# A change to a kernel

A Trainium2 kernel in raw Bass. Each change is traced through the code before it is run; then its result is given, and at the end why.

## The inputs

From the reference program:

~~~python
kernel_name = 'mk_seq_preln_d1_jaxref_r4_8f208d'
~~~

The reference program's inputs, by name, type and shape:

~~~text
L0_attn_x: float32 [2, 2048, 256]
L0_attn_W: float32 [256, 1024]
L0_attn_b: float32 [1024]
L0_attn_input_bias: float32 [256]
L0_attn_scale: float32 [256]
L0_ffn_ln_gamma: float32 [256]
L0_ffn_ln_beta: float32 [256]
L0_ffn_fc1_q: int32 [256, 1024]
L0_ffn_fc1_scales: float32 [2, 1024]
L0_ffn_fc1_bias: float32 [1024]
L0_ffn_fc2_q: int32 [1024, 256]
L0_ffn_fc2_scales: float32 [8, 256]
L0_ffn_fc2_bias: float32 [256]
~~~

## The kernel

This version passes the check below. Parts that the changes do not touch are left out, as marked.

~~~python
from contextlib import ExitStack
import concourse.bass as bass
from concourse import mybir
F32 = mybir.dt.float32
F32R = mybir.dt.float32r
I32 = mybir.dt.int32
ALU = mybir.AluOpType
ACT = mybir.ActivationFunctionType
P = 128
SEQS, STEPS, D = 2, 2048, 256
GATES, F = 4 * D, 1024
T = 512
TT = T // P
CHUNKS = SEQS * STEPS // T
KD = D // P
KF = F // P
GJ = GATES // P
CAP = 10.0
EPS_N, EPS_RMS, EPS_LN = 1e-6, 1e-8, 1e-5
ZERO_POINT = 128.0
GATE_ORDER = [0, 1, 2, 3, 6, 7, 4, 5]
I_TILES, F_TILES, Z_TILES, O_TILES = (0, 1), (2, 3), (4, 5), (6, 7)
COL_B, COL_IB, COL_GAMMA, COL_BETA, COL_B1 = 0, GJ, GJ + KD, GJ + 2 * KD, GJ + 3 * KD
COLS = COL_B1 + KF
XBUFS = 5
YBUFS = 4
def at(c, per, k):
    return per * c + k
def exists(c):
    return 0 <= c < CHUNKS
def layer(nc, x, w_gates, cols, scale_row, fc1_q, fc1_scales, fc2_q, fc2_scales, b2_row, out):
    x_view = x.rearrange("s (c t p) d -> s c p t d", t=TT, p=P)
    out_view = out.rearrange("s (c t p) d -> s c p t d", t=TT, p=P)
    with ExitStack() as ctx:
        def sb(name, shape, dt=F32):
            return ctx.enter_context(nc.sbuf_tensor(name, shape, dt))
        def ps(name, shape):
            return ctx.enter_context(nc.psum_tensor(name, shape, F32))
        def sem(name):
            return ctx.enter_context(nc.semaphore(name))
# ... lines 41 to 58 left out
        b2_bc = sb("b2_bc", [P, D])
        rows = sb("rows", [P, XBUFS, TT, D])
# ... lines 61 to 67 left out
        y_hi = sb("y_hi", [P, KF, T], F32R)
        y_lo = sb("y_lo", [P, KF, T], F32R)
        rec = [sb(f"rec{s}", [P, 3, KD, T]) for s in range(2)]
        f_gate = sb("f_gate", [P, 2, KD, T])
        o_gate = sb("o_gate", [P, 2, KD, T])
# ... lines 73 to 90 left out
        mm_ps = ps("mm_ps", [P, 4, T])
        z_ps = ps("z_ps", [P, 2, 2, D])
        t_ps = ps("t_ps", [P, 2, T])
        def z_bank(u):
            return z_ps[:, u].rearrange("p n d -> p (n d)")
        def gate_bank(c, j):
            if c == 1 and j in Z_TILES:
                return z_bank(j - Z_TILES[0])
            return mm_ps[:, (j + 2) % 4 if c == 2 or (c == 1 and j in O_TILES) else j % 4]
        def fc1_bank(c, j):
            if c == 0 and j in (4, 5):
                return z_bank(j - 4)
            return mm_ps[:, j % 4 if c > 0 or j >= 6 else (j + 2) % 4]
        def xt(c):
            return [y_hi[:, 0:KD], y_lo[:, 0:KD]] if c == 1 else [xt_hi[:], xt_lo[:]]
        ident_ready, half_ready = sem("ident_ready"), sem("half_ready")
        wg_in = [sem(f"wg_in{k}") for k in range(KD)]
        q1_in, q2_in, s1_in, s2_in, col_in, row_in, b2_in = (sem(n) for n in (
            "q1_in", "q2_in", "s1_in", "s2_in", "col_in", "row_in", "b2_in"))
        bias_ready, b2_halved, carry_zeroed = sem("bias_ready"), sem("b2_halved"), sem("carry_zeroed")
        wg_split_hi, wg_split_lo = sem("wg_split_hi"), sem("wg_split_lo")
        w1_scaled, w1_rounded, w1_ready = sem("w1_scaled"), sem("w1_rounded"), sem("w1_ready")
        w2_scaled, w2_rounded, w2_ready = (sem(n) for n in ("w2_scaled", "w2_rounded", "w2_ready"))
        beta_w1, b1_ready = sem("beta_w1"), sem("b1_ready")
        x_half_landed = sem("x_half_landed")
        x_landed = [sem(f"x_landed{b}") for b in range(XBUFS)]
        out_landed = [sem(f"out_landed{u}") for u in range(2)]
        ln1_stat, ln1_r, xn_done = sem("ln1_stat"), sem("ln1_r"), sem("xn_done")
        xt_ready, xt_hi_done, xt_lo_done = sem("xt_ready"), sem("xt_hi_done"), sem("xt_lo_done")
        pre_done, gate_done = sem("pre_done"), sem("gate_done")
        i_ready, iz_ready = sem("i_ready"), sem("iz_ready")
        max_done, den_done, num_done, carried = (sem(n) for n in ("max_done", "den_done", "num_done", "carried"))
        denom_ready, recip_done = sem("denom_ready"), sem("recip_done")
        oc_ready = sem("oc_ready")
        newton_done, h_done, ht_ready = sem("newton_done"), sem("h_done"), sem("ht_ready")
# ... lines 126 to 128 left out
        base_r, base_done = sem("base_r"), sem("base_done")
# ... lines 130 to 132 left out
        fc2_done, final_done = sem("fc2_done"), sem("final_done")
        block = ctx.enter_context(nc.Block())
        @block.sync
        def _(sp):
            def load_x(c):
                if c >= XBUFS:
                    for u in range(2):
                        sp.wait_ge(out_landed[u], at(c - XBUFS, 16, 16))
                sp.dma_start(rows[:, c % XBUFS], x_view[c % SEQS, c // SEQS]).then_inc(x_landed[c % XBUFS], 16)
            sp.dma_start(rows[:, 0, 0:2], x_view[0, 0, :, 0:2]).then_inc(x_half_landed, 16)
            sp.dma_start(wg_raw[:, 0], w_gates[0:P, :]).then_inc(wg_in[0], 16)
            sp.dma_start(col[:], cols).then_inc(col_in, 16)
            load_x(1)
            load_x(2)
            sp.dma_start(q1[:], fc1_q.rearrange("(k p) f -> p k f", p=P)).then_inc(q1_in, 16)
            sp.dma_start(s1[:], fc1_scales.partition_broadcast(P)).then_inc(s1_in, 16)
            sp.dma_start(scale_bc[:], scale_row.partition_broadcast(P)).then_inc(row_in, 16)
            sp.dma_start(q2[:], fc2_q.rearrange("(k p) f -> p k f", p=P)).then_inc(q2_in, 16)
            sp.wait_ge(wg_split_lo, KD)
            sp.dma_start(s2, fc2_scales.partition_broadcast(P)).then_inc(s2_in, 16)
            sp.dma_start(b2_bc[:], b2_row.partition_broadcast(P)).then_inc(b2_in, 16)
            load_x(3)
            load_x(4)
            for c in range(CHUNKS):
                for u in range(2):
                    sp.wait_ge(final_done, at(c, 2, u + 1))
                    sp.dma_start(out_view[c % SEQS, c // SEQS, :, 2 * u:2 * u + 2],
                                 rows[:, c % XBUFS, 2 * u:2 * u + 2]).then_inc(out_landed[u], 16)
                if exists(c + XBUFS):
                    load_x(c + XBUFS)
            for u in range(2):
                sp.wait_ge(out_landed[u], 16 * CHUNKS)
        @block.tensor
        def _(pe):
            def three_passes(dst, w_pair, w_at, a_pair, a_at, start, stop):
                (wh, wl), (ah, al) = w_pair, a_pair
                pe.matmul(dst, wh[w_at], ah[a_at], start=start, stop=False)
                pe.matmul(dst, wh[w_at], al[a_at], start=False, stop=False)
                return pe.matmul(dst, wl[w_at], ah[a_at], start=False, stop=stop)
            def gates(c, tiles):
                x_hi, x_lo = xt(c)
                for j in tiles:
                    if c == 1 and j in Z_TILES:
                        pass
                    elif c == 1 and j in O_TILES:
                        pe.wait_ge(gate_done, at(1, 8, j - 5))
                    elif j >= 4:
                        pe.wait_ge(gate_done, at(c, 8, j - 3))
                    elif c == 3 and j < 2:
                        pe.wait_ge(silu_done, at(0, 8, j + 3))
                    elif c >= 3:
                        pe.wait_ge(silu_done, at(c - 3, 8, j + 5))
                    elif c == 2 and j < 2:
                        pe.wait_ge(gate_done, at(1, 8, j + 3))
                    elif c >= 1:
                        pe.wait_ge(gate_done, at(c - 1, 8, j + 5))
                    dst = gate_bank(c, j)
                    f = slice(GATE_ORDER[j] * P, GATE_ORDER[j] * P + P)
                    if j > 0:
                        for k in range(KD):
                            ins = three_passes(dst, (wg_hi, wg_lo), (slice(None), k, f), (x_hi, x_lo),
                                               (slice(None), k), k == 0, k == KD - 1)
                        ins.then_inc(pre_done, 1)
                        continue
                    for k in range(KD):
                        pe.wait_ge(xt_hi_done, at(c, 2, k + 1))
                        if c == 0:
                            pe.wait_ge(wg_split_lo, k + 1)
                        pe.matmul(dst, wg_hi[:, k, f], x_hi[:, k], start=(k == 0), stop=False)
                        pe.matmul(dst, wg_lo[:, k, f], x_hi[:, k], start=False, stop=False)
                    for k in range(KD):
                        pe.wait_ge(xt_lo_done, at(c, 2, k + 1))
                        ins = pe.matmul(dst, wg_hi[:, k, f], x_lo[:, k], start=False, stop=(k == KD - 1))
                    ins.then_inc(pre_done, 1)
            def fc1(c, tiles):
                for j in tiles:
                    if c == 0 and j in (4, 5):
                        pe.wait_ge(b1_ready, 1)
                    elif c == 0 and j >= 6:
                        pe.wait_ge(silu_done, at(0, 8, j - 5))
                    elif j >= 4:
                        pe.wait_ge(silu_done, at(c, 8, j - 3))
                    elif exists(c + 2):
                        pe.wait_ge(gate_done, at(c + 2, 8, j + 5))
                    else:
                        pe.wait_ge(silu_done, at(c - 1, 8, j + 5))
                    dst = fc1_bank(c, j)
                    f = slice(j * P, j * P + P)
                    if j > 0:
                        for k in range(KD):
                            ins = three_passes(dst, (w1_hi, w1_lo), (slice(None), k, f), (gt_hi, gt_lo),
                                               (slice(None), k), k == 0, k == KD - 1)
                        ins.then_inc(fc1_done, 1)
                        continue
                    for k in range(KD):
                        pe.wait_ge(gt_hi_done, at(c, 2, k + 1))
                        if c == 0 and k == 0:
                            pe.wait_ge(w1_ready, 1)
                        pe.matmul(dst, w1_hi[:, k, f], gt_hi[:, k], start=(k == 0), stop=False)
                        pe.matmul(dst, w1_lo[:, k, f], gt_hi[:, k], start=False, stop=False)
                    for k in range(KD):
                        pe.wait_ge(gt_lo_done, at(c, 2, k + 1))
                        ins = pe.matmul(dst, w1_hi[:, k, f], gt_lo[:, k], start=False, stop=(k == KD - 1))
                    ins.then_inc(fc1_done, 1)
            def fc2(c, tiles):
                for n in tiles:
                    u = n // 2
                    if n % 2 == 0:
                        if c >= 1:
                            pe.wait_ge(final_done, at(c - 1, 2, u + 1))
                        elif n == 0:
                            pe.wait_ge(silu_done, at(0, 8, 6))
                            pe.wait_ge(w2_ready, 1)
                    for k in range(KF):
                        if n == 0:
                            pe.wait_ge(y_lo_done, at(c, 8, k + 1))
                        ins = three_passes(z_ps[:, u, n % 2], (y_hi, y_lo), (slice(None), k, slice(n * P, n * P + P)),
                                           (w2_hi, w2_lo), (slice(None), k), k == 0, k == KF - 1)
                    if n % 2:
                        ins.then_inc(fc2_done, 1)
            def fc2_both(c, half):
                for k in range(KF):
                    for u in range(2):
                        if half == 0 and k == 0:
                            pe.wait_ge(final_done, at(c - 1, 2, u + 1))
                        if half == 0 and u == 0:
                            pe.wait_ge(y_lo_done, at(c, 8, k + 1))
                        n = 2 * u + half
                        ins = three_passes(z_ps[:, u, half], (y_hi, y_lo), (slice(None), k, slice(n * P, n * P + P)),
                                           (w2_hi, w2_lo), (slice(None), k), k == 0, k == KF - 1)
                        if half and k == KF - 1:
                            ins.then_inc(fc2_done, 1)
            def x_turned(c):
                pe.wait_ge(xn_done, at(c, 4, 4))
                for k in range(KD):
                    if c in (1, 2):
                        pe.wait_ge(xt_lo_done, at(c - 1, 2, k + 1))
                    elif c >= 3:
                        pe.wait_ge(gt_lo_done, at(c - 3, 2, k + 1))
                    for n in range(TT):
                        ins = pe.transpose(t_ps[:, k, n * P:(n + 1) * P], xn[:, n, k * P:(k + 1) * P], ident[:])
                    ins.then_inc(xt_ready, 1)
            def g_turned(c):
                pe.wait_ge(g_done, at(c, 4, 4))
                for k in range(KD):
                    pe.wait_ge(hs_done, at(c, 4, 2 * k + 2))
                    for n in range(TT):
                        ins = pe.transpose(t_ps[:, k, n * P:(n + 1) * P], g[:, n, k * P:(k + 1) * P], ident[:])
                    ins.then_inc(gt_ready, 1)
            def h_turned(c):
                pe.wait_ge(h_done, at(c, 1, 1))
                for u in range(2):
                    if exists(c + 2):
                        pe.wait_ge(xt_lo_done, at(c + 2, 2, u + 1))
                    else:
                        pe.wait_ge(gt_lo_done, at(c - 1, 2, u + 1))
                    for n in range(2):
                        for k in range(KD):
                            to = (2 * n + k) * P
                            tok = (2 * u + n) * P
                            ins = pe.transpose(t_ps[:, u, to:to + P], rec[c % 2][:, 0, k, tok:tok + P], ident[:])
                    ins.then_inc(ht_ready, 1)
            def shifted_bias():
                pe.wait_ge(w1_scaled, 1)
                pe.wait_ge(gate_done, at(1, 8, 6))
                for j in range(KF):
                    for k in range(KD):
                        ins = pe.matmul(z_ps[:, 0, 0, j:j + 1], w1_f[:, k, j * P:(j + 1) * P],
                                        col[:, COL_BETA + k:COL_BETA + k + 1], start=(k == 0), stop=(k == KD - 1))
                ins.then_inc(beta_w1, 1)
            pe.wait_ge(ident_ready, 2)
            for n in range(TT):
                pe.wait_ge(xn_done, n + 1)
                for k in range(KD):
                    ins = pe.transpose(t_ps[:, k, n * P:(n + 1) * P], xn[:, n, k * P:(k + 1) * P], ident[:])
                    if n == TT - 1:
                        ins.then_inc(xt_ready, 1)
            gates(0, range(0, 5))
            x_turned(1)
# ... lines 312 to 319 left out
            g_turned(0)
            fc1(0, range(0, 6))
            x_turned(3)
            fc1(0, range(6, KF))
            gates(3, range(0, 2))
            h_turned(1)
            gates(3, range(2, GJ))
            fc2(0, range(0, 3))
            g_turned(1)
            fc2(0, range(3, TT))
            fc1(1, range(0, 2))
            x_turned(4)
            fc1(1, range(2, 6))
            h_turned(2)
            fc1(1, range(6, KF))
            for t in range(4, CHUNKS - 1):
                gates(t, range(GJ))
                g_turned(t - 2)
                fc2(t - 3, range(0, 2))
                x_turned(t + 1)
                fc2(t - 3, range(2, TT))
                h_turned(t - 1)
                fc1(t - 2, range(KF))
            gates(7, range(GJ))
            g_turned(5)
            fc2(4, range(TT))
            h_turned(6)
# ... lines 347 to 359 left out
        def _(act):
            def gates(c, tiles):
                s = c % 2
                for j in tiles:
                    if c >= 2 and j == 0:
                        act.wait_ge(h_done, at(c - 2, 1, 1))
                    act.wait_ge(pre_done, at(c, 8, j + 1))
                    bias, tile = gate_bias[:, j:j + 1], gate_bank(c, j)
                    if j in I_TILES:
                        ins = act.activation(rec[s][:, 1, j], tile, ACT.Tanh, bias=bias, scale=1.0 / CAP)
                    elif j in F_TILES:
                        ins = act.activation(f_gate[:, s, j - 2], tile, ACT.Sigmoid, bias=bias, scale=-1.0)
                    elif j in Z_TILES:
                        ins = act.activation(rec[s][:, 2, j - 4], tile, ACT.Tanh, bias=bias)
                    else:
                        ins = act.activation(o_gate[:, s, j - 6], tile, ACT.Sigmoid, bias=bias)
                    ins.then_inc(gate_done, 1)
            def exp_i(c):
                act.wait_ge(gate_done, at(c, 8, 2))
                act.activation(rec[c % 2][:, 1], rec[c % 2][:, 1], ACT.Exp, scale=CAP).then_inc(i_ready, 1)
            def reciprocal(c):
                r = rec[c % 2][:, 1]
                act.wait_ge(denom_ready, at(c, 1, 1))
                act.activation(r, rec[c % 2][:, 0], ACT.Ln).then_inc(recip_done, 1)
                act.wait_ge(recip_done, at(c, 2, 1))
                act.activation(r, r, ACT.Exp, scale=-1.0).then_inc(recip_done, 1)
            def x_normalised(c):
                act.wait_ge(ln1_r, at(c, 2, 2))
                act.wait_ge(xt_ready, at(c - 1, 2, 2))
                for n in range(TT):
                    act.activation(xn[:, n], rows[:, c % XBUFS, n], ACT.Identity, bias=nr1[:, c % 2, n:n + 1],
                                   scale=r1[:, c % 2, n:n + 1]).then_inc(xn_done, 1)
            def x_high(c):
                if c == 2:
                    act.wait_ge(pre_done, at(0, 8, 8))
                elif c >= 3:
                    act.wait_ge(pre_done, at(c - 1, 8, 8))
                for k in range(KD):
                    act.wait_ge(xt_ready, at(c, 2, k + 1))
                    act.activation(xt(c)[0][:, k], t_ps[:, k], ACT.Copy).then_inc(xt_hi_done, 1)
            def g_high(c):
                for k in range(KD):
                    act.wait_ge(gt_ready, at(c, 2, k + 1))
                    act.activation(gt_hi[:, k], t_ps[:, k], ACT.Copy,
                                   scale=col[:, COL_GAMMA + k:COL_GAMMA + k + 1]).then_inc(gt_hi_done, 1)
            def square_sums(c):
                for n in range(TT):
                    if n % 2 == 0:
                        act.wait_ge(ht_ready, at(c, 2, n // 2 + 1))
                    act.activation(g[:, n], t_ps[:, n // 2, n % 2 * D:n % 2 * D + D], ACT.Square,
                                   accum_out=sumsq[:, c % 2, n:n + 1]).then_inc(sq_done, 1)
            def g_normalised(c):
                act.wait_ge(ln2_r, at(c, 2, 2))
                for n in range(TT):
                    act.activation(g[:, n], rows[:, c % XBUFS, n], ACT.Identity, bias=nr2[:, 1, n:n + 1],
                                   scale=r2[:, 1, n:n + 1]).then_inc(g_done, 1)
            def silu_alone(c, tiles):
                for j in tiles:
                    act.wait_ge(fc1_done, at(c, 8, j + 1))
                    if c >= 1 or j >= YBUFS:
                        act.wait_ge(y_lo_done, at(c, 8, j + 1 - YBUFS))
                    act.activation(y[:, j % YBUFS], fc1_bank(c, j), ACT.Silu, bias=b1_all[:, j:j + 1]
                                   ).then_inc(silu_done, 1)
            def silu(c, tiles):
                for j in tiles:
                    act.wait_ge(fc1_done, at(c, 8, j + 1))
                    if c >= 1 or j >= YBUFS:
                        act.wait_ge(y_lo_done, at(c, 8, j + 1 - YBUFS))
                    act.activation(y[:, j % YBUFS], fc1_bank(c, j), ACT.Silu, bias=b1_all[:, j:j + 1]
                                   ).then_inc(silu_done, 1)
                    act.wait_ge(silu_done, at(c, 8, j + 1))
                    act.activation(y_hi[:, j], y[:, j % YBUFS], ACT.Copy).then_inc(y_hi_done, 1)
            act.dma_start(rows[:, 0, 2:TT], x_view[0, 0, :, 2:TT]).then_inc(x_landed[0], 16)
            act.dma_start(wg_raw[:, 1], w_gates[P:2 * P, :]).then_inc(wg_in[1], 16)
            act.preload_act_table_set("sigmoid_and_others")
# ... lines 435 to 477 left out
            act.wait_ge(w2_scaled, 1)
            act.activation(w2_hi[:], w2_f, ACT.Copy).then_inc(w2_rounded, 1)
            gates(3, range(4, GJ))
            act.preload_act_table_set("natural_log_exp_and_others")
            exp_i(3)
            g_normalised(1)
            x_normalised(4)
            g_high(1)
            reciprocal(2)
            act.preload_act_table_set("silu_and_others")
            silu(1, range(0, 2))
            x_high(4)
            silu(1, range(2, 6))
            square_sums(2)
            silu(1, range(6, KF))
            act.preload_act_table_set("sigmoid_and_others")
            for t in range(4, CHUNKS - 1):
                gates(t, range(0, 7))
                x_normalised(t + 1)
                gates(t, range(7, GJ))
                g_high(t - 2)
                act.preload_act_table_set("natural_log_exp_and_others")
                reciprocal(t - 1)
                exp_i(t)
                x_high(t + 1)
                act.preload_act_table_set("silu_and_others")
                square_sums(t - 1)
# ... lines 505 to 525 left out
        def _(dve):
            def ln1_sums(c):
                b = c % XBUFS
                if c == 0:
                    dve.wait_ge(x_half_landed, 16)
                else:
                    dve.wait_ge(x_landed[b], at(c // XBUFS, 16, 16))
                for n in range(TT):
                    if c == 0 and n == 2:
                        dve.wait_ge(x_landed[0], 16)
                    dve.bn_stats(bn1[:, n], rows[:, b, n]).then_inc(ln1_stat, 1)
            def ln1_means(c):
                s = c % 2
                dve.wait_ge(ln1_stat, at(c, 10, TT))
                for n in range(TT):
                    dve.bn_aggr(mv1[:, n], bn1[:, n]).then_inc(ln1_stat, 1)
                dve.wait_ge(ln1_stat, at(c, 10, 2 * TT))
                if c >= 2:
                    dve.wait_ge(ln1_r, at(c - 2, 2, 2))
                dve.tensor_scalar(ve1[:, s], mv1[:, :, 1], EPS_LN, None, ALU.add).then_inc(ln1_stat, 1)
                dve.tensor_scalar(nm1[:, s], mv1[:, :, 0], -1.0, None, ALU.mult).then_inc(ln1_stat, 1)
            def ln1(c):
                ln1_sums(c)
                ln1_means(c)
            def x_normalised(c):
                dve.wait_ge(ln1_r, at(c, 2, 2))
                if c >= 1:
                    dve.wait_ge(xt_ready, at(c - 1, 2, 2))
                for n in range(TT):
                    dve.tensor_scalar(xn[:, n], rows[:, c % XBUFS, n], r1[:, c % 2, n:n + 1], nr1[:, c % 2, n:n + 1],
                                      ALU.mult, ALU.add).then_inc(xn_done, 1)
            def x_low(c):
                for k in range(KD):
                    dve.wait_ge(xt_hi_done, at(c, 2, k + 1))
                    dve.tensor_tensor(xt(c)[1][:, k], t_ps[:, k], xt(c)[0][:, k].bitcast(F32), ALU.subtract
                                      ).then_inc(xt_lo_done, 1)
            def g_low(c):
                for k in range(KD):
                    dve.wait_ge(gt_hi_done, at(c, 2, k + 1))
                    dve.scalar_tensor_tensor(out=gt_lo[:, k], in0=t_ps[:, k],
                                             scalar=col[:, COL_GAMMA + k:COL_GAMMA + k + 1],
                                             in1=gt_hi[:, k].bitcast(F32), op0=ALU.mult, op1=ALU.subtract
                                             ).then_inc(gt_lo_done, 1)
            def maximum(c, blocks):
                s = c % 2
                dve.wait_ge(i_ready, at(c, 1, 1))
                dve.wait_ge(gate_done, at(c, 8, 4))
                if c >= 2:
                    dve.wait_ge(ht_ready, at(c - 2, 2, 2))
                    dve.wait_ge(carried, at(c - 2, 2, 2))
                else:
                    dve.wait_ge(carry_zeroed, 2)
                for k in blocks:
                    dve.tensor_tensor_scan(rec[s][:, 0, k], f_gate[:, s, k], rec[s][:, 1, k], carry[:, s, 0, k:k + 1],
                                           ALU.mult, ALU.max).then_inc(max_done, 1)
            def denominators(c, blocks):
                s = c % 2
                dve.wait_ge(iz_ready, at(c, 1, 1))
                for k in blocks:
                    dve.tensor_tensor_scan(rec[s][:, 1, k], f_gate[:, s, k], rec[s][:, 1, k], carry[:, s, 1, k:k + 1],
                                           ALU.mult, ALU.add).then_inc(den_done, 1)
            def divisor(c):
                s = c % 2
                dve.wait_ge(max_done, at(c, 2, 2))
                dve.wait_ge(den_done, at(c, 2, 2))
                dve.tensor_copy(carry[:, s, 0:2], rec[s][:, 0:2, :, T - 1]).then_inc(carried, 1)
                dve.wait_ge(carried, at(c, 2, 1))
                dve.scalar_tensor_tensor(out=rec[s][:, 0], in0=rec[s][:, 0], scalar=EPS_N, in1=rec[s][:, 1],
                                         op0=ALU.mult, op1=ALU.add).then_inc(denom_ready, 1)
            def numerators(c):
                s = c % 2
                for k in range(KD):
                    dve.tensor_tensor_scan(rec[s][:, 2, k], f_gate[:, s, k], rec[s][:, 2, k], carry[:, s, 2, k:k + 1],
                                           ALU.mult, ALU.add).then_inc(num_done, 1)
                dve.wait_ge(num_done, at(c, 2, 2))
                dve.tensor_copy(carry[:, s, 2], rec[s][:, 2, :, T - 1]).then_inc(carried, 1)
            def input_times_z(c):
                r = rec[c % 2]
                dve.wait_ge(i_ready, at(c, 1, 1))
                dve.wait_ge(gate_done, at(c, 8, 6))
                dve.tensor_tensor(r[:, 2], r[:, 2], r[:, 1], ALU.mult).then_inc(iz_ready, 1)
            def o_times_c(c):
                oc = rec[c % 2][:, 2]
                dve.wait_ge(carried, at(c, 2, 2))
                dve.wait_ge(gate_done, at(c, 8, 8))
                dve.tensor_tensor(oc, oc, o_gate[:, c % 2], ALU.mult).then_inc(oc_ready, 1)
            def newton(c):
                d = rec[c % 2][:, 0]
                dve.wait_ge(recip_done, at(c, 2, 2))
                dve.tensor_tensor(d, d, rec[c % 2][:, 1], ALU.mult).then_inc(newton_done, 1)
            def refined(c):
                v = rec[c % 2][:, 1]
                dve.wait_ge(newton_done, at(c, 2, 1))
                dve.scalar_tensor_tensor(out=v, in0=rec[c % 2][:, 0], scalar=2.0, in1=v, op0=ALU.subtract,
                                         op1=ALU.mult, reverse0=True).then_inc(newton_done, 1)
            def h(c):
                dve.wait_ge(newton_done, at(c, 2, 2))
                dve.wait_ge(oc_ready, at(c, 1, 1))
                dve.tensor_tensor(rec[c % 2][:, 0], rec[c % 2][:, 1], rec[c % 2][:, 2], ALU.mult).then_inc(h_done, 1)
            def mean_square(c):
                dve.wait_ge(sq_done, at(c, 4, 4))
                dve.tensor_scalar(meansq[:, c % 2], sumsq[:, c % 2], 1.0 / D, EPS_RMS, ALU.mult, ALU.add
                                  ).then_inc(ms_ready, 1)
            def h_scaled(c):
                dve.wait_ge(rrms_ready, at(c, 1, 1))
                for n in range(TT):
                    dve.scalar_tensor_tensor(out=g[:, n], in0=t_ps[:, n // 2, n % 2 * D:n % 2 * D + D],
                                             scalar=rrms[:, c % 2, n:n + 1], in1=scale_bc[:],
                                             op0=ALU.mult, op1=ALU.mult).then_inc(hs_done, 1)
            def residual(c):
                b = c % XBUFS
                dve.wait_ge(hs_done, at(c, 4, 4))
                dve.wait_ge(xn_done, at(c, 4, 4))
                dve.tensor_tensor(rows[:, b], rows[:, b], g[:], ALU.add).then_inc(x1_done, 1)
            def ln2_sums(c):
                dve.wait_ge(x1_done, at(c, 1, 1))
                for n in range(TT):
                    dve.bn_stats(bn2[:, n], rows[:, c % XBUFS, n]).then_inc(ln2_stat, 1)
            def ln2(c):
                s = c % 2
                dve.wait_ge(ln2_stat, at(c, 11, TT))
                for n in range(TT):
                    dve.bn_aggr(mv2[:, n], bn2[:, n]).then_inc(ln2_stat, 1)
                dve.wait_ge(ln2_stat, at(c, 11, 2 * TT))
                if c >= 2:
                    dve.wait_ge(base_r, at(c - 2, 3, 3))
                dve.tensor_scalar(ve2[:, s, 1], mv2[:, :, 1], 1.0 + EPS_LN, EPS_LN * EPS_LN, ALU.mult, ALU.add
                                  ).then_inc(ln2_stat, 1)
                dve.tensor_scalar(nm2[:, s], mv2[:, :, 0], -1.0, None, ALU.mult).then_inc(ln2_stat, 1)
                dve.tensor_scalar(ve2[:, s, 0], mv2[:, :, 1], EPS_LN, None, ALU.add).then_inc(ln2_stat, 1)
            def y_high(c, j):
                dve.wait_ge(silu_done, at(c, 8, j + 1))
                dve.tensor_copy(y_hi[:, j], y[:, j % YBUFS]).then_inc(y_hi_done, 1)
            def y_low(c, tiles):
                for j in tiles:
                    dve.wait_ge(y_hi_done, at(c, 8, j + 1))
                    dve.tensor_tensor(y_lo[:, j], y[:, j % YBUFS], y_hi[:, j].bitcast(F32), ALU.subtract
                                      ).then_inc(y_lo_done, 1)
            def final(c, u):
                b = c % XBUFS
                dve.wait_ge(fc2_done, at(c, 2, u + 1))
                dve.wait_ge(base_done, at(c, 5, 5))
                dve.scalar_tensor_tensor(out=rows[:, b, 2 * u:2 * u + 2], in0=z_ps[:, u], scalar=0.5,
                                         in1=rows[:, b, 2 * u:2 * u + 2], op0=ALU.mult, op1=ALU.add
                                         ).then_inc(final_done, 1)
            dve.memset(minus_half[:], -0.5).then_inc(half_ready, 1)
            dve.memset(carry[:, :, 0], 1.0).then_inc(carry_zeroed, 1)
            dve.memset(carry[:, :, 1:3], 0.0).then_inc(carry_zeroed, 1)
            ln1(0)
            x_normalised(0)
            for k in range(KD):
# ... lines 677 to 681 left out
            dve.scalar_tensor_tensor(out=gate_bias[:, 0:2], in0=col[:, 0:2], scalar=1.0,
                                     in1=col[:, COL_IB:COL_IB + KD], op0=ALU.mult, op1=ALU.add).then_inc(bias_ready, 1)
            dve.tensor_scalar(gate_bias[:, 2:4], col[:, 2:4], -1.0, None, ALU.mult)
            dve.tensor_copy(gate_bias[:, 4:6], col[:, 6:8])
            dve.tensor_copy(gate_bias[:, 6:8], col[:, 4:6]).then_inc(bias_ready, 1)
            dve.wait_ge(bias_ready, 2)
            dve.tensor_scalar(gate_bias[:, 0:2], gate_bias[:, 0:2], 1.0 / CAP, None, ALU.mult).then_inc(bias_ready, 1)
            ln1(1)
            ln1(2)
# ... lines 691 to 693 left out
            dve.scalar_tensor_tensor(out=w1_f, in0=q1[:], scalar=-ZERO_POINT, in1=s1[:],
                                     op0=ALU.add, op1=ALU.mult).then_inc(w1_scaled, 1)
            dve.wait_ge(w1_scaled, 1)
            dve.tensor_copy(w1_hi[:, 0], w1_f[:, 0]).then_inc(w1_rounded, 1)
# ... lines 698 to 735 left out
            dve.scalar_tensor_tensor(out=w2_f, in0=q2[:], scalar=-ZERO_POINT, in1=s2,
                                     op0=ALU.add, op1=ALU.mult).then_inc(w2_scaled, 1)
            y_low(0, range(2, 4))
            for j in range(4, KF):
# ... lines 740 to 750 left out
            maximum(2, range(KD))
            denominators(2, range(KD))
            divisor(2)
            numerators(2)
            g_low(1)
            newton(2)
            o_times_c(2)
            refined(2)
            y_low(1, range(0, 1))
            h(2)
            y_low(1, range(1, 2))
            x_low(4)
            final(0, 0)
            final(0, 1)
            y_low(1, range(2, 4))
            maximum(3, range(KD))
            y_low(1, range(4, 5))
            mean_square(2)
            y_low(1, range(5, 6))
            h_scaled(2)
            residual(2)
            ln2_sums(2)
            ln2(2)
            for t in range(4, CHUNKS - 1):
                y_low(t - 3, range(6, KF))
                ln1(t + 1)
                denominators(t - 1, range(KD))
                divisor(t - 1)
                numerators(t - 1)
                g_low(t - 2)
                newton(t - 1)
                refined(t - 1)
                final(t - 3, 0)
                h(t - 1)
                x_low(t + 1)
                maximum(t, range(KD))
                final(t - 3, 1)
                mean_square(t - 1)
                y_low(t - 2, range(0, 1))
                h_scaled(t - 1)
                y_low(t - 2, range(1, 2))
                residual(t - 1)
                y_low(t - 2, range(2, 3))
                ln2_sums(t - 1)
                y_low(t - 2, range(3, 4))
                ln2(t - 1)
                y_low(t - 2, range(4, 6))
            y_low(4, range(6, KF))
            denominators(6, range(KD))
            divisor(6)
            numerators(6)
            o_times_c(6)
            newton(6)
            refined(6)
            h(6)
            g_low(5)
            input_times_z(7)
            maximum(7, range(KD))
            final(4, 0)
            denominators(7, range(KD))
            divisor(7)
            final(4, 1)
            mean_square(6)
            y_low(5, range(0, 1))
            h_scaled(6)
            y_low(5, range(1, 2))
            residual(6)
            y_low(5, range(2, 3))
            ln2_sums(6)
            y_low(5, range(3, 4))
            ln2(6)
            y_low(5, range(4, KF))
            numerators(7)
            o_times_c(7)
            newton(7)
            g_low(6)
            refined(7)
            h(7)
            final(5, 0)
            final(5, 1)
            mean_square(7)
            y_low(6, range(0, 1))
            h_scaled(7)
            y_low(6, range(1, 2))
            residual(7)
            y_low(6, range(2, 3))
            ln2_sums(7)
            y_low(6, range(3, 4))
            ln2(7)
            y_low(6, range(4, KF))
            g_low(7)
            final(6, 0)
            final(6, 1)
            y_low(7, range(KF))
            final(7, 0)
            final(7, 1)
        @block.gpsimd
        def _(pool):
            def ln1_root(c):
                s = c % 2
                pool.wait_ge(ln1_stat, at(c, 10, 10))
                if c >= 2:
                    pool.wait_ge(xn_done, at(c - 2, 4, 4))
                pool.tensor_tensor(r1[:, s], ve1[:, s], minus_half[:], ALU.pow).then_inc(ln1_r, 1)
                pool.wait_ge(ln1_r, at(c, 2, 1))
                pool.tensor_tensor(nr1[:, s], nm1[:, s], r1[:, s], ALU.mult).then_inc(ln1_r, 1)
            def input_times_z(c):
                r = rec[c % 2]
                pool.wait_ge(i_ready, at(c, 1, 1))
                pool.wait_ge(gate_done, at(c, 8, 6))
                pool.tensor_tensor(r[:, 2], r[:, 2], r[:, 1], ALU.mult).then_inc(iz_ready, 1)
            def o_times_c(c):
                oc = rec[c % 2][:, 2]
                pool.wait_ge(carried, at(c, 2, 2))
                pool.wait_ge(gate_done, at(c, 8, 8))
                pool.tensor_tensor(oc, oc, o_gate[:, c % 2], ALU.mult).then_inc(oc_ready, 1)
            def rms_root(c):
                pool.wait_ge(ms_ready, at(c, 1, 1))
                pool.tensor_tensor(rrms[:, c % 2], meansq[:, c % 2], minus_half[:], ALU.pow).then_inc(rrms_ready, 1)
            def ln2_root(c):
                s = c % 2
                pool.wait_ge(ln2_stat, at(c, 11, 11))
                if c >= 1:
                    pool.wait_ge(g_done, at(c - 1, 4, 4))
                pool.tensor_tensor(r2[:, 1], ve2[:, s, 1], minus_half[:], ALU.pow).then_inc(ln2_r, 1)
                pool.wait_ge(ln2_r, at(c, 2, 1))
                pool.tensor_tensor(nr2[:, 1], nm2[:, s], r2[:, 1], ALU.mult).then_inc(ln2_r, 1)
            def g_normalised(c):
                pool.wait_ge(ln2_r, at(c, 2, 2))
                for n in range(TT):
                    pool.tensor_scalar(g[:, n], rows[:, c % XBUFS, n], r2[:, 1, n:n + 1], nr2[:, 1, n:n + 1],
                                       ALU.mult, ALU.add).then_inc(g_done, 1)
            def base(c):
                s, b = c % 2, c % XBUFS
                pool.wait_ge(ln2_stat, at(c, 11, 11))
                if c >= 1:
                    pool.wait_ge(base_done, at(c - 1, 5, 4))
                pool.tensor_tensor(r2[:, 0], ve2[:, s, 0], minus_half[:], ALU.pow).then_inc(base_r, 1)
                pool.wait_ge(base_r, at(c, 3, 1))
                pool.tensor_tensor(nr2[:, 0], nm2[:, s], r2[:, 0], ALU.mult).then_inc(base_r, 1)
                pool.tensor_scalar(up2[:], r2[:, 0], 1.0, None, ALU.add).then_inc(base_r, 1)
                pool.wait_ge(base_r, at(c, 3, 3))
                pool.wait_ge(g_done, at(c, 4, 4))
                for n in range(TT):
                    pool.tensor_scalar(rows[:, b, n], rows[:, b, n], up2[:, n:n + 1], nr2[:, 0, n:n + 1],
                                       ALU.mult, ALU.add).then_inc(base_done, 1)
            def base_bias(c):
                b = c % XBUFS
                pool.wait_ge(base_done, at(c, 5, 4))
                pool.tensor_tensor(rows[:, b], rows[:, b], b2_bc[:].unsqueeze(1).to_broadcast([P, TT, D]), ALU.add
                                   ).then_inc(base_done, 1)
            pool.memset(ident[:], 0.0).then_inc(ident_ready, 1)
            pool.wait_ge(ident_ready, 1)
            pool.affine_select(out=ident[:], in_=ident[:], compare_op=ALU.not_equal, fill=1.0, base=0,
                               pattern=[[-1, P]], channel_multiplier=1).then_inc(ident_ready, 1)
            pool.wait_ge(half_ready, 1)
            ln1_root(0)
            ln1_root(1)
            ln1_root(2)
            input_times_z(0)
            pool.wait_ge(b2_in, 16)
            pool.tensor_scalar(b2_bc[:], b2_bc[:], 0.5, 0.0, ALU.mult, ALU.add).then_inc(b2_halved, 1)
            rms_root(0)
            pool.wait_ge(x1_done, at(0, 1, 1))
            input_times_z(1)
            ln2_root(0)
            ln1_root(3)
            rms_root(1)
            ln1_root(4)
            ln2_root(1)
            base(0)
            pool.wait_ge(b2_halved, 1)
            base_bias(0)
            pool.wait_ge(h_done, at(2, 1, 1))
            input_times_z(3)
            rms_root(2)
            ln2_root(2)
            g_normalised(2)
            ln1_root(5)
            base(1)
            base_bias(1)
            o_times_c(3)
            pool.wait_ge(h_done, at(3, 1, 1))
            input_times_z(4)
            rms_root(3)
            base(2)
            base_bias(2)
            ln2_root(3)
            g_normalised(3)
            for t in range(5, CHUNKS - 1):
                ln1_root(t + 1)
                base(t - 2)
                o_times_c(t - 1)
                base_bias(t - 2)
                pool.wait_ge(h_done, at(t - 1, 1, 1))
                input_times_z(t)
                rms_root(t - 1)
                ln2_root(t - 1)
                g_normalised(t - 1)
            base(5)
            base_bias(5)
            rms_root(6)
            ln2_root(6)
            pool.wait_ge(h_done, at(7, 1, 1))
            base(6)
            base_bias(6)
            rms_root(7)
            ln2_root(7)
            g_normalised(7)
            base(7)
            base_bias(7)
def kernel(L0_attn_x, L0_attn_W, L0_attn_b, L0_attn_input_bias, L0_attn_scale, L0_ffn_ln_gamma, L0_ffn_ln_beta,
           L0_ffn_fc1_q, L0_ffn_fc1_scales, L0_ffn_fc1_bias, L0_ffn_fc2_q, L0_ffn_fc2_scales, L0_ffn_fc2_bias):
    import numpy as np
    import concourse.bacc as bacc
    from concourse.bass_utils import run_bass_kernel_spmd
    def by_partition(v):
        return np.asarray(v).reshape(-1, P).T
    arrays = {
        "x": np.asarray(L0_attn_x),
        "w_gates": np.asarray(L0_attn_W),
        "cols": np.ascontiguousarray(np.concatenate([by_partition(v) for v in (
            L0_attn_b, L0_attn_input_bias, L0_ffn_ln_gamma, L0_ffn_ln_beta, L0_ffn_fc1_bias)], axis=1)),
        "scale_row": np.asarray(L0_attn_scale),
        "fc1_q": np.asarray(L0_ffn_fc1_q),
        "fc1_scales": np.asarray(L0_ffn_fc1_scales),
        "fc2_q": np.asarray(L0_ffn_fc2_q),
        "fc2_scales": np.asarray(L0_ffn_fc2_scales),
        "b2_row": np.asarray(L0_ffn_fc2_bias),
    }
    nc = bacc.Bacc("TRN2", target_bir_lowering=False, num_devices=1)
    args = [nc.dram_tensor(n, a.shape, mybir.dt.from_np(a.dtype), kind="ExternalInput").ap() for n, a in arrays.items()]
    out = nc.dram_tensor("out", (SEQS, STEPS, D), F32, kind="ExternalOutput").ap()
    layer(nc, *args, out)
    r = run_bass_kernel_spmd(nc, [arrays], core_ids=[0])
    return r.results[0]["out"]
~~~

## The check

Each version is built for the chip and then run in the instruction-level simulator with its race detector on. The run must end, and the outputs must be finite and agree with the reference within bounds. A version can fail by a data race, a semaphore race, a deadlock, NaN or inf, wrong values, a read of memory that it has not written, or a refusal by the build. The simulator fills memory that was never written with NaN and refuses most reads of bytes that still belong to an earlier tile. The race detector takes semaphore waits and drains, with what follows from them, as order. Queue order serves between TensorE's matmuls and transposes, except in the row-tile case below; on another engine it does not order a compute instruction's write after an earlier compute instruction's read, whatever the distance. It also counts as data races, when nothing orders them, two engines on one PSUM bank and 32-partition quadrant, reads included; two matmuls from different row tiles of one tiling mode into one bank and quadrant; and two Pool instructions in which different Q7 cores both read or both write the same 16 partitions, the cores being counted from each operand's start partition. A wait on an engine's compute instruction covers its earlier compute instructions. Most reads of SBUF or PSUM bytes last written under another tensor's name are refused, padding included.

## Change 1, to the kernel above

~~~diff
--- before.py
+++ after.py
@@ -101,6 +101,10 @@
             if c == 0 and j in (4, 5):
                 return z_bank(j - 4)
             return mm_ps[:, j % 4 if c > 0 or j >= 6 else (j + 2) % 4]
+        def fc2_out(c, n):
+            if c == CHUNKS - 1 and n == TT - 1:
+                return mm_ps[:, 0, 0:D]
+            return z_ps[:, n // 2, n % 2]
         def xt(c):
             return [y_hi[:, 0:KD], y_lo[:, 0:KD]] if c == 1 else [xt_hi[:], xt_lo[:]]
         ident_ready, half_ready = sem("ident_ready"), sem("half_ready")
@@ -154,14 +158,18 @@
             load_x(3)
             load_x(4)
             for c in range(CHUNKS):
-                for u in range(2):
+                for u in range(2 if c < CHUNKS - 1 else 1):
                     sp.wait_ge(final_done, at(c, 2, u + 1))
                     sp.dma_start(out_view[c % SEQS, c // SEQS, :, 2 * u:2 * u + 2],
                                  rows[:, c % XBUFS, 2 * u:2 * u + 2]).then_inc(out_landed[u], 16)
                 if exists(c + XBUFS):
                     load_x(c + XBUFS)
-            for u in range(2):
-                sp.wait_ge(out_landed[u], 16 * CHUNKS)
+            c = CHUNKS - 1
+            for n in range(2, TT):
+                sp.wait_ge(final_done, at(c, 2, n))
+                sp.dma_start(out_view[c % SEQS, c // SEQS, :, n], rows[:, c % XBUFS, n]).then_inc(out_landed[1], 16)
+            sp.wait_ge(out_landed[0], 16 * CHUNKS)
+            sp.wait_ge(out_landed[1], 16 * (CHUNKS + 1))
         @block.tensor
         def _(pe):
             def three_passes(dst, w_pair, w_at, a_pair, a_at, start, stop):
@@ -246,9 +254,9 @@
                     for k in range(KF):
                         if n == 0:
                             pe.wait_ge(y_lo_done, at(c, 8, k + 1))
-                        ins = three_passes(z_ps[:, u, n % 2], (y_hi, y_lo), (slice(None), k, slice(n * P, n * P + P)),
+                        ins = three_passes(fc2_out(c, n), (y_hi, y_lo), (slice(None), k, slice(n * P, n * P + P)),
                                            (w2_hi, w2_lo), (slice(None), k), k == 0, k == KF - 1)
-                    if n % 2:
+                    if n % 2 or (c == CHUNKS - 1 and n == 2):
                         ins.then_inc(fc2_done, 1)
             def fc2_both(c, half):
                 for k in range(KF):
@@ -329,9 +337,9 @@
             fc2(0, range(3, TT))
             fc1(1, range(0, 2))
             x_turned(4)
-            fc1(1, range(2, 6))
+            fc1(1, range(2, 5))
             h_turned(2)
-            fc1(1, range(6, KF))
+            fc1(1, range(5, KF))
             for t in range(4, CHUNKS - 1):
                 gates(t, range(GJ))
                 g_turned(t - 2)
@@ -487,9 +495,9 @@
             act.preload_act_table_set("silu_and_others")
             silu(1, range(0, 2))
             x_high(4)
-            silu(1, range(2, 6))
+            silu(1, range(2, 5))
             square_sums(2)
-            silu(1, range(6, KF))
+            silu(1, range(5, KF))
             act.preload_act_table_set("sigmoid_and_others")
             for t in range(4, CHUNKS - 1):
                 gates(t, range(0, 7))
@@ -661,6 +669,18 @@
                     dve.wait_ge(y_hi_done, at(c, 8, j + 1))
                     dve.tensor_tensor(y_lo[:, j], y[:, j % YBUFS], y_hi[:, j].bitcast(F32), ALU.subtract
                                       ).then_inc(y_lo_done, 1)
+            def base_bias(c):
+                b = c % XBUFS
+                dve.wait_ge(b2_halved, 1)
+                dve.wait_ge(base_done, at(c, 5, 4))
+                dve.tensor_tensor(rows[:, b], rows[:, b], b2_bc[:].unsqueeze(1).to_broadcast([P, TT, D]), ALU.add
+                                  ).then_inc(base_done, 1)
+            def last_final(n):
+                b = (CHUNKS - 1) % XBUFS
+                dve.wait_ge(fc2_done, at(CHUNKS - 1, 2, n))
+                dve.wait_ge(base_done, at(CHUNKS - 1, 5, 5))
+                dve.scalar_tensor_tensor(out=rows[:, b, n], in0=fc2_out(CHUNKS - 1, n), scalar=0.5, in1=rows[:, b, n],
+                                         op0=ALU.mult, op1=ALU.add).then_inc(final_done, 1)
             def final(c, u):
                 b = c % XBUFS
                 dve.wait_ge(fc2_done, at(c, 2, u + 1))
@@ -760,29 +780,37 @@
             h(2)
             y_low(1, range(1, 2))
             x_low(4)
+            base_bias(0)
+            y_low(1, range(2, 3))
+            mean_square(2)
+            y_low(1, range(3, 4))
             final(0, 0)
+            h_scaled(2)
+            y_low(1, range(4, 5))
+            residual(2)
+            y_low(1, range(5, 6))
             final(0, 1)
-            y_low(1, range(2, 4))
+            ln2_sums(2)
+            y_low(1, range(6, 7))
+            ln2(2)
+            y_low(1, range(7, KF))
             maximum(3, range(KD))
-            y_low(1, range(4, 5))
-            mean_square(2)
-            y_low(1, range(5, 6))
-            h_scaled(2)
-            residual(2)
-            ln2_sums(2)
-            ln2(2)
             for t in range(4, CHUNKS - 1):
-                y_low(t - 3, range(6, KF))
+                if t > 4:
+                    y_low(t - 3, range(6, KF))
                 ln1(t + 1)
                 denominators(t - 1, range(KD))
                 divisor(t - 1)
                 numerators(t - 1)
+                o_times_c(t - 1)
                 g_low(t - 2)
+                base_bias(t - 3)
                 newton(t - 1)
                 refined(t - 1)
                 final(t - 3, 0)
                 h(t - 1)
                 x_low(t + 1)
+                input_times_z(t)
                 maximum(t, range(KD))
                 final(t - 3, 1)
                 mean_square(t - 1)
@@ -800,6 +828,7 @@
             divisor(6)
             numerators(6)
             o_times_c(6)
+            base_bias(4)
             newton(6)
             refined(6)
             h(6)
@@ -821,6 +850,7 @@
             ln2(6)
             y_low(5, range(4, KF))
             numerators(7)
+            base_bias(5)
             o_times_c(7)
             newton(7)
             g_low(6)
@@ -828,22 +858,26 @@
             h(7)
             final(5, 0)
             final(5, 1)
+            y_low(6, range(0, 1))
+            base_bias(6)
+            y_low(6, range(1, 2))
             mean_square(7)
-            y_low(6, range(0, 1))
+            y_low(6, range(2, 3))
             h_scaled(7)
-            y_low(6, range(1, 2))
+            y_low(6, range(3, 4))
             residual(7)
-            y_low(6, range(2, 3))
+            y_low(6, range(4, 5))
             ln2_sums(7)
-            y_low(6, range(3, 4))
             ln2(7)
-            y_low(6, range(4, KF))
+            y_low(6, range(5, KF))
             g_low(7)
             final(6, 0)
             final(6, 1)
+            base_bias(7)
             y_low(7, range(KF))
             final(7, 0)
-            final(7, 1)
+            last_final(2)
+            last_final(3)
         @block.gpsimd
         def _(pool):
             def ln1_root(c):
@@ -859,11 +893,6 @@
                 pool.wait_ge(i_ready, at(c, 1, 1))
                 pool.wait_ge(gate_done, at(c, 8, 6))
                 pool.tensor_tensor(r[:, 2], r[:, 2], r[:, 1], ALU.mult).then_inc(iz_ready, 1)
-            def o_times_c(c):
-                oc = rec[c % 2][:, 2]
-                pool.wait_ge(carried, at(c, 2, 2))
-                pool.wait_ge(gate_done, at(c, 8, 8))
-                pool.tensor_tensor(oc, oc, o_gate[:, c % 2], ALU.mult).then_inc(oc_ready, 1)
             def rms_root(c):
                 pool.wait_ge(ms_ready, at(c, 1, 1))
                 pool.tensor_tensor(rrms[:, c % 2], meansq[:, c % 2], minus_half[:], ALU.pow).then_inc(rrms_ready, 1)
@@ -894,11 +923,6 @@
                 for n in range(TT):
                     pool.tensor_scalar(rows[:, b, n], rows[:, b, n], up2[:, n:n + 1], nr2[:, 0, n:n + 1],
                                        ALU.mult, ALU.add).then_inc(base_done, 1)
-            def base_bias(c):
-                b = c % XBUFS
-                pool.wait_ge(base_done, at(c, 5, 4))
-                pool.tensor_tensor(rows[:, b], rows[:, b], b2_bc[:].unsqueeze(1).to_broadcast([P, TT, D]), ALU.add
-                                   ).then_inc(base_done, 1)
             pool.memset(ident[:], 0.0).then_inc(ident_ready, 1)
             pool.wait_ge(ident_ready, 1)
             pool.affine_select(out=ident[:], in_=ident[:], compare_op=ALU.not_equal, fill=1.0, base=0,
@@ -919,46 +943,26 @@
             ln1_root(4)
             ln2_root(1)
             base(0)
-            pool.wait_ge(b2_halved, 1)
-            base_bias(0)
             pool.wait_ge(h_done, at(2, 1, 1))
             input_times_z(3)
             rms_root(2)
             ln2_root(2)
             g_normalised(2)
-            ln1_root(5)
-            base(1)
-            base_bias(1)
-            o_times_c(3)
-            pool.wait_ge(h_done, at(3, 1, 1))
-            input_times_z(4)
-            rms_root(3)
-            base(2)
-            base_bias(2)
-            ln2_root(3)
-            g_normalised(3)
-            for t in range(5, CHUNKS - 1):
+            for t in range(4, CHUNKS - 1):
                 ln1_root(t + 1)
-                base(t - 2)
-                o_times_c(t - 1)
-                base_bias(t - 2)
-                pool.wait_ge(h_done, at(t - 1, 1, 1))
-                input_times_z(t)
+                base(t - 3)
                 rms_root(t - 1)
                 ln2_root(t - 1)
                 g_normalised(t - 1)
+            base(4)
             base(5)
-            base_bias(5)
             rms_root(6)
             ln2_root(6)
-            pool.wait_ge(h_done, at(7, 1, 1))
             base(6)
-            base_bias(6)
             rms_root(7)
             ln2_root(7)
             g_normalised(7)
             base(7)
-            base_bias(7)
 def kernel(L0_attn_x, L0_attn_W, L0_attn_b, L0_attn_input_bias, L0_attn_scale, L0_ffn_ln_gamma, L0_ffn_ln_beta,
            L0_ffn_fc1_q, L0_ffn_fc1_scales, L0_ffn_fc1_bias, L0_ffn_fc2_q, L0_ffn_fc2_scales, L0_ffn_fc2_bias):
     import numpy as np
~~~

### Trace

1. Hunks in order.
 - `fc2_out`: sends chunk 7, n=3 to `mm_ps[:, 0, 0:D]`.
 - sync: the last chunk's second half goes out as two DMAs, with final waits 16*8 and 16*9.
 - `fc2`: new destination and an extra `fc2_done` for c=7, n=2.
 - PE and ACT: `h_turned(2)` and `square_sums(2)` come one fc1 tile earlier.
 - DVE: new `base_bias` and `last_final`; reordered steady loop and tail; `o_times_c` and `input_times_z` for t>=4 move here.
 - Pool: `base_bias`, `o_times_c` and the later `input_times_z` are removed, with `wait_ge(b2_halved, 1)` and the `h_done` waits of chunks 3 to 5 and 7. The loop now runs `base(t - 3)`, and the tail runs `base(4)`, `base(5)` back to back.

2. Does `fc2_done` match? Through chunk 6 it reaches 14. If `fc2(7)` issues the last chunk, n=1 gives 15, n=2 gives 16 and n=3 gives 17. `final(7, 0)` waits 15; `last_final(2)` and `last_final(3)` wait 16 and 17. The PE tail is left out, so the choice of `fc2` over `fc2_both` there cannot be read. With `fc2` the counts agree.

3. Bank of n=3: is mm bank 0 free? Its last fc1 user is j=4 of chunk 7, read by `silu`. The n=0 loop waits `y_lo_done` at(7,8,8)=64, which follows every silu of that chunk. `last_final(2)` reads z bank 1 while PE writes mm bank 0, so the banks differ. The output is 256 fp32 in one bank.

4. Sync: `final_done` is 15 after `final(7, 0)`, then 16 and 17. The waits are at(7,2,2)=16 and at(7,2,3)=17. `out_landed[1]` gets 7+2=9 DMAs, 144=16*9; `out_landed[0]` gets 8. These agree.

5. Can the earlier `h_turned(2)` deadlock? It needs `h_done` 3 and `xt_lo_done` at(4,2,2)=10. DVE issues `h(2)` and `x_low(4)` before `base_bias(0)`. fc1(1) j=4 needs only silu j=0. ACT's silu j=4 needs `y_lo_done` 9, from `y_low(1, range(0, 1))`. `mean_square(2)` needs `square_sums(2)`, which needs no later y_low. `h_scaled(2)` needs Pool's `rms_root(2)`, behind `input_times_z(3)`, whose `exp_i(3)` ACT issues before `silu(1, ...)`. No cycle appears.

6. `base_bias(0)` waits `b2_halved` 1 and `base_done` 4. Pool's `base(0)` needs the ln2 statistics and `g_done` of chunk 0, both earlier. Operands are SBUF fp32 with a broadcast input, legal on VectorE. `final(0, 0)` waits 5.

7. `iz_ready`: Pool issues chunk 3, DVE chunks 4 to 6. `denominators(3)` on DVE waits 4 before `input_times_z(4)` can increment to 5, so the two engines' increments are ordered. `exp_i(4)` follows `reciprocal(3)` on ACT, and DVE has issued `divisor(3)` by then. `o_times_c(3)` waits `carried`, which covers the numerators and the carry copy; `h(3)` waits `oc_ready`. ACT rewrites `rec` and `o_gate` of that parity only after `h_done`.

8. Pool buffers: `ln2(t - 1)` waits `base_r` of chunk t-3, and Pool issues `base(t - 3)` in the same trip before `rms_root(t - 1)`. For t=4 that is base(1), for t=6 base(3). In the tail, `ln2(6)` needs base(4) and `ln2(7)` needs base(5), both issued ahead of the respective roots. No cycle.

9. `base_done` now has two incrementing engines: four by Pool in `base(c)`, one by DVE in `base_bias(c)`. `base(c)` waits only `base_done, at(c - 1, 5, 4)`, one short of the bias. Can Pool's next increments overtake the bias?
 - Chunks 0 and 1: between `base(0)` and `base(1)` stands `rms_root(2)`, waiting for `mean_square(2)`, issued after `base_bias(0)` on DVE. That wait covers it.
 - Middle, t=5: `base(2)`, then `rms_root(4)` waits for `mean_square(4)`, after `base_bias(2)`. Ordered.
 - t=6: `base(3)`, `rms_root(5)` likewise covers `base_bias(3)`. The count is 20 when base(4) starts.

10. Tail: `base(4)` brings 21 to 24. `base(5)` waits 24, met by Pool's own increments, and `g_done` 24, already met after Pool's `g_normalised(5)`. It then increments four times. DVE's `base_bias(4)` waits 24 too and adds one after `o_times_c(6)`. Nothing orders Pool's first base(5) increment against DVE's bias increment, so value 25 can come from either. `final(4, 0)` waits `at(4, 5, 5)` = 25. That is a wait which different increments can meet.

11. Is the data itself safe? `base_bias(4)` is followed on DVE by `newton(6)`, `refined(6)`, whose `newton_done` waits cover the bias before `final(4, 0)` reads rows[4]. Pool's base(5) writes rows[0]. So no data race arises here; the values stay right. The semaphore wait is still ambiguous.

12. Does it recur? `base_bias(5)` waits 29, which needs all of base(5) and bias 4, so it is exact. Pool's `base(6)` also waits 29, after `rms_root(6)`, which covers DVE only up to `mean_square(6)`, before `base_bias(5)`. The removed `pool.wait_ge(h_done, at(7, 1, 1))` would have covered it, since `h(7)` follows the bias. Now value 30 can come from base(6) or bias 5, and `final(5, 0)` waits 30. For base(7), `rms_root(7)` waits for `mean_square(7)`, after `base_bias(6)`; ordered.

13. The reordered `y_low(6, ...)` against `mean_square(7)` depends on ACT and PE tails left out; the printed lines show no cycle.

14. Weighing: counts, banks and buffers close. The remaining fault is `base_done` in the tail, unordered increments from Pool and DVE with waits at 25 and 30. It is present on every schedule as an ordering gap, though DVE already holds its own increment when it waits, which leaves some chance that the detector accepts it. The forecast is a semaphore race, first at `final(4, 0)`.

Verdict before the run: it fails with a semaphore race (chance of passing: 30 in 100).

### Result

The version passed the check. It also gave the right result on a Trainium2 chip.

## Why change 1 passed

A near version failed with a data race:

~~~text
PsumBankConflict: PSUM bank conflict (core 0): DVE READ(z_ps) and the earlier PE WRITE(z_ps) both use PSUM bank 5, partitions 0-31, and nothing orders them: the earlier instruction is PE instruction #1740 and engine DVE is only synchronized with PE instructions through #1720.
Prior Instruction I-2197 :  PE Matmult out=[dt.float32@z_ps_set+768:[[1024, 128], [1, 256]]] in=[dt.float32r@w2_lo_set+1536:[[2048, 128], [1, 256]], dt.float32r@y_hi_set+3456:[[4096, 128], [1, 128]]] start_tensor_calc=False stop_tensor_calc=False tile_size=(128, 128) tile_position=(0, 0) 
[cut]
~~~

From that version to this one:

~~~diff
--- before.py
+++ after.py
@@ -102,4 +102,8 @@
                 return z_bank(j - 4)
             return mm_ps[:, j % 4 if c > 0 or j >= 6 else (j + 2) % 4]
+        def fc2_out(c, n):
+            if c == CHUNKS - 1 and n == TT - 1:
+                return mm_ps[:, 0, 0:D]
+            return z_ps[:, n // 2, n % 2]
         def xt(c):
             return [y_hi[:, 0:KD], y_lo[:, 0:KD]] if c == 1 else [xt_hi[:], xt_lo[:]]
@@ -251,5 +255,5 @@
                         if n == 0:
                             pe.wait_ge(y_lo_done, at(c, 8, k + 1))
-                        ins = three_passes(z_ps[:, u, n % 2], (y_hi, y_lo), (slice(None), k, slice(n * P, n * P + P)),
+                        ins = three_passes(fc2_out(c, n), (y_hi, y_lo), (slice(None), k, slice(n * P, n * P + P)),
                                            (w2_hi, w2_lo), (slice(None), k), k == 0, k == KF - 1)
                     if n % 2 or (c == CHUNKS - 1 and n == 2):
@@ -676,5 +680,5 @@
                 dve.wait_ge(fc2_done, at(CHUNKS - 1, 2, n))
                 dve.wait_ge(base_done, at(CHUNKS - 1, 5, 5))
-                dve.scalar_tensor_tensor(out=rows[:, b, n], in0=z_ps[:, 1, n % 2], scalar=0.5, in1=rows[:, b, n],
+                dve.scalar_tensor_tensor(out=rows[:, b, n], in0=fc2_out(CHUNKS - 1, n), scalar=0.5, in1=rows[:, b, n],
                                          op0=ALU.mult, op1=ALU.add).then_inc(final_done, 1)
             def final(c, u):
~~~

The easiest place to break is the last chunk's output, where DVE starts on tile 2 while PE still computes tile 3. `last_final(2)` waits `fc2_done` 16, the increment after n=2, so n=3's 24 matmuls are unordered with its read.

In the near version both tiles lay in `z_ps[:, 1]`. The message's write at offset 768 is u=1, second half: n=3 in bank 5. DVE was synchronized through PE #1720, and #1740 is 20 later, inside those 24. The DVE read is likely `last_final(2)`; the message does not name the call.

The line that prevents this is `return mm_ps[:, 0, 0:D]`, used by writer and reader alike. Bank 0's previous user is fc1 tile 4 of chunk 7. The n=0 loop waits `y_lo_done` up to 64, which follows that tile's SiLU read. `last_final(3)` waits 17, after n=3. The deciding rule, two engines on one bank and quadrant must be ordered, is in the PSUM page and in the message.

`base_done` also holds. `final(4, 0)` waits 25, but by then the first 24 increments (20 from Pool, 4 from earlier biases) and the increment of `base_bias(4)` are already ordered before it, the latter through the `newton_done` waits. Extra Pool increments cannot release it early. That this is why the detector stayed silent is likely; no message says so.

The trace in hindsight. The forecast was wrong. Step 10 went wrong at "That is a wait which different increments can meet". It assumed that two unordered increments make a wait ambiguous, without asking whether the required ones were already ordered before it. Step 11 held the answer: `refined(6)` waits `newton_done` of `newton(6)`, issued after `base_bias(4)`, so DVE's increment has landed before `final(4, 0)`. `base_bias(4)` itself waits 24, all of which are needed. Twenty-four plus one is 25 without any Pool increment from `base(5)`. The last sentence of step 11, "The semaphore wait is still ambiguous", is therefore false as well.

Step 12 repeats the error at 30. `base_bias(5)` waits 29, and `newton(7)` and `refined(7)` then cover its increment before `final(5, 0)`. The Pool waits are exact too: 29 is 24 Pool plus 5 bias increments, and 34 is 28 plus 6.

Step 14 ranked this redundant wait as the fault. Step 3 had closed the real bank risk correctly, though it did not name the overlap of n=3 with the n=2 read as the chief danger.

To carry over. When an added second engine increments a shared semaphore, first sum the increments already ordered before each wait; if they reach its value, a later unordered increment cannot release it early. When a PSUM drain is split per tile, check that the next tile's matmuls write another bank.
